# A change to a kernel

A Trainium2 kernel in raw Bass. Each change is traced through the code before it is run; then its result is given, and at the end why.

## The inputs

From the reference program:

~~~python
kernel_name = 'mk_flamingo_gated_d1_seqx_r8_66e871'
~~~

The reference program's inputs, by name, type and shape:

~~~text
x: float32 [8, 256, 128]
ctx_1024: float32 [8, 64, 128]
g_xattn: float32 [1]
g_ffn: float32 [1]
L0_xattn_Wq: float32 [128, 128]
L0_xattn_bq: float32 [128]
L0_xattn_Wk: float32 [128, 128]
L0_xattn_bk: float32 [128]
L0_xattn_Wv: float32 [128, 128]
L0_xattn_bv: float32 [128]
L0_xattn_Wo: float32 [128, 128]
L0_xattn_bo: float32 [128]
L0_ffn_w_router: float32 [128, 8]
L0_ffn_w1: float32 [8, 128, 512]
L0_ffn_b1: float32 [8, 512]
L0_ffn_w2: float32 [8, 512, 128]
L0_ffn_b2: float32 [8, 128]
~~~

## The kernel

This version passes the check below. Parts that the changes do not touch are left out, as marked.

~~~python
import concourse.bass as bass
import numpy as np
from concourse import mybir
from contextlib import ExitStack
F32 = mybir.dt.float32
BF16 = mybir.dt.bfloat16
I32 = mybir.dt.int32
U32 = mybir.dt.uint32
ALU = mybir.AluOpType
ACT = mybir.ActivationFunctionType
AX = mybir.AxisListType
P = 128
B, S, D = 8, 256, 128
N = 64
HEADS = 16
HD = D // HEADS
TOPK = 32
E_N = 8
F = 512
FC = F // P
TILES = B * S // P
PAIRS = HEADS // 2
VW = 2 * HD + 2
SCALE = float(HD) ** -0.5
NEG = -3.0e38
DROP = -float(2 ** 100)
HN = N // 2
HALF = TOPK // 2
DROPPED = P * HEADS * (N - TOPK)
EPS = 1e-5
# ... lines 31 to 37 stand in the diff
C_UPTO = C_EDGE + CT
C_UNIT = C_UPTO + E_N * E_N
C_BEFORE = C_UNIT + UNITS
C_W = C_BEFORE + P
LOOPS = ((4, 8), (10, 14))
FIRST_UNITS = 10
def build(nc, t):
    ctx = ExitStack()
    with ctx:
        def sb(name, shape, dt=F32):
            return ctx.enter_context(nc.sbuf_tensor(name, shape, dt))
        def ps(name, shape):
            return ctx.enter_context(nc.psum_tensor(name, shape, F32))
        def sem(name):
            return ctx.enter_context(nc.semaphore(name))
        x_all = sb("x_all", [P, TILES, D])
        const = sb("const", [P, C_W])
        ident = const[:, C_ID:C_ID + P]
# ... lines 56 to 60 left out
        ones_row = sb("ones_row", [1, P])
        ones_col = sb("ones_col", [P, 1])
# ... lines 63 to 66 left out
        wo = sb("wo", [P, D])
# ... lines 68 to 71 left out
        bv_row = sb("bv_row", [1, D])
        bo_row = sb("bo_row", [1, D])
        gates = sb("gates", [P, 2])
        tg = sb("tg", [P, 2])
        k_t = sb("k_t", [P, B, N])
        kb = sb("kb", [P, B, HEADS, N])
# ... lines 78 to 81 left out
        xn = sb("xn", [P, 2, D])
        xn_t = sb("xn_t", [P, 2, P])
# ... lines 84 to 90 stand in the diff
        limit = sb("limit", [P, HEADS])
        row_max = sb("row_max", [P, 2, HEADS])
        z_sb = sb("z_sb", [P, 2, PAIRS, P])
        drop = sb("drop", [P, 2, HEADS, N], BF16)
        count = sb("count", [P, 1])
        count_all = sb("count_all", [1, 1], I32)
        work = sb("work", [P, HEADS, N])
        work8 = sb("work8", [P, HEADS, 8])
        drop_id = sb("drop_id", [P, P], BF16)
        p_t = sb("p_t", [P, PAIRS, P])
        rden = sb("rden", [P, HEADS])
        cn = sb("cn", [P, D])
        c_t = sb("c_t", [P, P])
# ... lines 104 to 117 left out
        share_all = sb("share_all", [P, TILES])
        chosen = sb("chosen", [P, TILES, E_N], BF16)
        before = sb("before", [P, P], BF16)
        ones_bf = sb("ones_bf", [P, P], BF16)
        full = sb("full", [P, E_N, CT])
        n_units = sb("n_units", [P, E_N])
        upto = sb("upto", [P, E_N, E_N])
        last_unit = sb("last_unit", [P, E_N])
        first_unit = sb("first_unit", [P, E_N])
        place = sb("place", [P, CT, E_N])
        place_own = sb("place_own", [P, CT, E_N])
        slot_f = sb("slot_f", [P, CT])
        slot = sb("slot", [P, CHUNKS, CT], U32)
        past = sb("past", [1, UNITS, E_N])
# ... lines 132 to 144 stand in the diff
        ps_y01 = [ps(f"ps_y{i}", [P, 512]) for i in range(2)]
        ps_y = [b[:, 0:D] for b in ps_y01]
        ps_rank = ps_y01[0][:, D:D + CT * E_N].rearrange("p (t e) -> p t e", e=E_N)
        ps_total = ps_y01[0][:, D + CT * E_N:D + (CT + 1) * E_N]
        ps_front = ps("ps_front", [P, 512])
        ps_xt, ps_q, ps_xs = ps_front[:, 0:128], ps_front[:, 128:256], ps_front[:, 256:384]
        ps_att = ps("ps_att", [P, 512])
        ps_pv = ps_att[:, 0:PAIRS * VW].rearrange("p (j v) -> p j v", v=VW)
        ps_c = ps_x2 = ps_att[:, 144:272]
        ps_o = ps_att[:, 272:400]
        ps_l = ps_att[:, 400:408]
        ps_count = ps_att[0:1, 408:409]
        x_first, x_rest = sem("x_first"), sem("x_rest")
        w_q, w_kv, w_late, w_moe, consts_in = sem("w_q"), sem("w_kv"), sem("w_late"), sem("w_moe"), sem("consts_in")
        consts_set, gate_ready = sem("consts_set"), sem("gate_ready")
        k_mm, k_ready, kb_zero, kb_ready = sem("k_mm"), sem("k_ready"), sem("kb_zero"), sem("kb_ready")
        v_mm, vb_zero, v_ready = sem("v_mm"), sem("vb_zero"), sem("v_ready")
        st1_raw, st1, var1, rsq1, r1 = sem("st1_raw"), sem("st1"), sem("var1"), sem("rsq1"), sem("r1")
        xn_ready, xt_mm, xt_ready, q_mm, q_ready = sem("xn_ready"), sem("xt_mm"), sem("xt_ready"), sem("q_mm"), sem("q_ready")
        s_mm, s_ready = sem("s_mm"), sem("s_ready")
        paired, max_ready, negated = sem("paired"), sem("max_ready"), sem("negated")
        found, removed = sem("found"), sem("removed")
        crossed, limit_ready, drop_ready, z_ready = sem("crossed"), sem("limit_ready"), sem("drop_ready"), sem("z_ready")
        count_mm, count_read, drop_ok = sem("count_mm"), sem("count_read"), sem("drop_ok")
        drop_id_set, p_mm, pt_ready = sem("drop_id_set"), sem("p_mm"), sem("pt_ready")
        pv_mm, rden_ready, cn_ready, c_mm, ct_ready, o_mm = sem("pv_mm"), sem("rden_ready"), sem("cn_ready"), sem("c_mm"), sem("ct_ready"), sem("o_mm")
        x1_ready = sem("x1_ready")
        st2_raw, st2, var2, rsq2, r2 = sem("st2_raw"), sem("st2"), sem("var2"), sem("rsq2"), sem("r2")
        xn2_kept = sem("xn2_kept")
        xn2_ready, x2_mm, x2_ready, l_mm = sem("xn2_ready"), sem("x2_mm"), sem("x2_ready"), sem("l_mm")
        top_ready, dl_ready, el_ready, idx_ready = sem("top_ready"), sem("dl_ready"), sem("el_ready"), sem("idx_ready")
        share_a, idxf_ready, share_ready, chosen_ready = sem("share_a"), sem("idxf_ready"), sem("share_ready"), sem("chosen_ready")
# ... lines 177 to 233 stand in the diff
            return k is None or k - lag >= n
        @block.sync
        def _(sp):
            sp.dma_start(x_all[:, 0:2, :], t["x"][:, 0:2, :]).then_inc(x_first, 16)
            sp.dma_start(const[:], t["const"]).then_inc(consts_in, 16)
            sp.dma_start(wq[:], t["wq"]).then_inc(w_q, 16)
            sp.dma_start(bq[:], t["bq"]).then_inc(w_q, 16)
            sp.dma_start(x_all[:, 2:TILES, :], t["x"][:, 2:TILES, :]).then_inc(x_rest, 16)
            sp.wait_ge(zeros_set, 1)
# ... lines 243 to 282 stand in the diff
            nc.gpsimd.memset(ones_row[:], 1.0).then_inc(consts_set, 1)
            nc.gpsimd.memset(half_neg[:], -0.5).then_inc(consts_set, 1)
            nc.gpsimd.memset(ones_col[:], 1.0).then_inc(consts_set, 1)
# ... lines 286 to 301 left out
                nc.gpsimd.tensor_scalar(r_[:, 1:2], mv_[:, 0:1], r_[:, 0:1], -1.0, ALU.mult, ALU.mult).then_inc(r_sem, 1)
            def spread_keys(b):
# ... lines 304 to 314 stand in the diff
            def gather(ch):
                pool.wait_ge(y_out, 16 * UNITS * (ch + 1))
# ... lines 317 to 323 stand in the diff
                    spread_keys(0)
                if has(kk, 0):
                    pool.wait_ge(max_ready, k + 1)
                    if later(kk, 0, 2):
                        pool.wait_ge(p_mm, k - 1)
                    nc.gpsimd.tensor_tensor(z_sb[:, par].rearrange("p j (h n) -> p (j h) n", h=2), s_sb[:, par],
                                            row_max[:, par].unsqueeze(2).to_broadcast([P, HEADS, N]),
                                            ALU.subtract).then_inc(z_ready, 1)
                if has(kk, 2):
# ... lines 333 to 338 stand in the diff
                    for b in range(1, B):
                        spread_keys(b)
# ... lines 341 to 349 stand in the diff
        def _(act):
            act.dma_start(wk[:], t["wk"]).then_inc(w_kv, 16)
# ... lines 352 to 355 left out
            act.dma_start(gates[:], t["gates"]).then_inc(w_late, 16)
            act.dma_start(wo[:], t["wo"]).then_inc(w_late, 16)
            act.dma_start(bo_row[:], t["bo"]).then_inc(w_late, 16)
            act.dma_start(wr[:], t["wr"]).then_inc(w_late, 16)
            for free_two in (xs_ready, h_ready, y_ready):
                act.sem_inc(free_two, 2)
            def norm(xin, r_, out, r_sem, n, out_sem):
                act.wait_ge(r_sem, n + 1)
                nc.scalar.activation(out, xin, ACT.Identity, scale=r_[:, 0:1], bias=r_[:, 1:2]).then_inc(out_sem, 1)
# ... lines 365 to 409 stand in the diff
                if att:
                    act.wait_ge(p_mm, k)
                    if later(kk, 1, 1):
# ... lines 413 to 419 stand in the diff
                    act.wait_ge(c_mm, k)
# ... lines 421 to 438 stand in the diff
                    nc.scalar.activation(xn_t[:, par, :], ps_xt, ACT.Copy).then_inc(xt_ready, 1)
                    if kk == -2:
# ... lines 441 to 446 stand in the diff
                    for hh in range(2):
                        rows = slice(64 * hh, 64 * hh + 64)
                        src = ps_p[rows, :, :].rearrange("p b (j h d) -> p b j h d", h=2, d=HD)[:, :, :, hh, :]
                        nc.scalar.activation(vb[rows, :, :, hh * HD:hh * HD + HD], src, ACT.Copy).then_inc(v_ready, 1)
                    act.wait_ge(w_late, 64)
# ... lines 452 to 454 left out
            nc.scalar.activation(k_t[:], ps_s[:, 0:8, :], ACT.Identity, bias=bk[:]).then_inc(k_ready, 1)
            run(step, -2, TILES + 2)(act)
            act.wait_ge(y_out, 16 * UNITS)
# ... lines 458 to 473 stand in the diff
                nc.vector.tensor_copy(work[:], s_sb[:, par])
                with dve.Fori(0, TOPK // 8):
                    dve.drain()
                    for h in range(HEADS):
                        nc.vector.max(work8[:, h, :], work[:, h, :])
                    dve.drain()
                    for h in range(HEADS):
                        nc.vector.match_replace(work[:, h, :], work8[:, h, :], work[:, h, :], NEG)
                dve.drain()
                nc.vector.tensor_scalar(drop[:, par], work[:], NEG, None, ALU.is_gt)
                dve.drain()
            def check_ties(k, par, kk):
                if not has(kk, 1):
                    return
                nxt = (par + 1) % 2
                dve.wait_ge(count_read, k)
# ... lines 490 to 493 left out
                dve.sem_inc(drop_ok, 1)
            def dispatch(ch):
                p0 = 10 * ch + 1
                dve.wait_ge(rank_mm, ch + 1)
                nc.vector.tensor_tensor(full[:], ps_total.unsqueeze(2).to_broadcast([P, E_N, CT]),
                                        edges.unsqueeze(1).to_broadcast([P, E_N, CT]), ALU.is_gt).then_inc(plan, 1)
                dve.wait_ge(plan, p0)
                nc.vector.tensor_reduce(n_units[:], full[:], AX.X, ALU.add).then_inc(plan, 1)
                dve.wait_ge(plan, p0 + 1)
                nc.vector.tensor_tensor(upto[:], n_units[:].unsqueeze(1).to_broadcast([P, E_N, E_N]),
                                        upto_mask.rearrange("p (a b) -> p a b", b=E_N), ALU.mult).then_inc(plan, 1)
                dve.wait_ge(plan, p0 + 2)
                nc.vector.tensor_reduce(last_unit[:], upto[:], AX.X, ALU.add).then_inc(plan, 1)
                dve.wait_ge(plan, p0 + 3)
                nc.vector.tensor_tensor(first_unit[:], last_unit[:], n_units[:], ALU.subtract).then_inc(plan, 1)
                dve.wait_ge(plan, p0 + 4)
                nc.vector.scalar_tensor_tensor(place[:], first_unit[:].unsqueeze(1).to_broadcast([P, CT, E_N]), float(P),
                                               ps_rank, ALU.mult, ALU.add).then_inc(plan, 1)
                dve.wait_ge(plan, p0 + 5)
                nc.vector.tensor_tensor(place_own[:], place[:], chosen[:, ch * CT:ch * CT + CT, :], ALU.mult).then_inc(plan, 1)
                dve.wait_ge(plan, p0 + 6)
                nc.vector.tensor_reduce(slot_f[:], place_own[:], AX.X, ALU.add).then_inc(plan, 1)
                nc.vector.tensor_tensor(past[:], last_unit[0:1, :].unsqueeze(1).to_broadcast([1, UNITS, E_N]),
                                        unit_no[0:1, :].unsqueeze(2).to_broadcast([1, UNITS, E_N]), ALU.is_le).then_inc(plan, 1)
                dve.wait_ge(plan, p0 + 7)
                nc.vector.tensor_copy(slot[:, ch, :], slot_f[:]).then_inc(slot_ready, 1)
                dve.wait_ge(plan, p0 + 8)
                nc.vector.tensor_reduce(expert_f[:], past[:], AX.X, ALU.add).then_inc(plan, 1)
                dve.wait_ge(plan, p0 + 9)
                nc.vector.tensor_scalar(expert[:, ch, :], expert_f[:], float(E_N - 1), None, ALU.min).then_inc(expert_ready, 1)
# ... lines 524 to 550 stand in the diff
                    dve.nop(nofuse=True)
                    nc.vector.max(top8[:], ps_l).then_inc(top_ready, 1)
                    dve.wait_ge(top_ready, k - 1)
                    nc.vector.tensor_scalar(dl[:], top8[:], top8[:, 0:1], None, ALU.subtract).then_inc(dl_ready, 1)
                    nc.vector.max_index(idx8[:], top8[:], ps_l).then_inc(idx_ready, 1)
# ... lines 556 to 562 stand in the diff
                    dve.wait_ge(el_ready, k - 1)
                    nc.vector.reciprocal(share[:], esum[:]).then_inc(share_a, 1)
                    dve.wait_ge(idxf_ready, k - 1)
                    nc.vector.tensor_scalar(chosen[:, bass.ds(k - 2, 1), :].rearrange("p a e -> p (a e)"), iota8, idxf[:],
                                            None, ALU.is_equal).then_inc(chosen_ready, 1)
# ... lines 568 to 576 stand in the diff
                    if kk == 0:
                        dve.wait_ge(x_rest, 16)
                    if later(kk, -2, 2):
                        dve.wait_ge(r1, k + 1)
                    nc.vector.bn_stats(stats[:, par, :], x_all[:, bass.ds(k + 2, 1), :].rearrange("p a d -> p (a d)")
                                       ).then_inc(st1_raw, 1)
                    dve.wait_ge(st1_raw, k + 3)
                    dve.nop(nofuse=True)
                    nc.vector.bn_aggr(mv[:, par, :], stats[:, par, :]).then_inc(st1, 1)
# ... lines 586 to 592 stand in the diff
                    nc.vector.reciprocal(rden[:].rearrange("p (j h) -> p j h", h=2), den).then_inc(rden_ready, 1)
                    dve.wait_ge(rden_ready, k)
                    nc.vector.tensor_tensor(cn[:].rearrange("p (j h d) -> p j h d", h=2, d=HD),
# ... lines 596 to 612 stand in the diff
                        dve.wait_ge(gate_ready, 1)
                    x1 = x1_all[:, bass.ds(k - 1, 1), :].rearrange("p a d -> p (a d)")
                    nc.vector.scalar_tensor_tensor(x1, ps_o, tg[:, 0:1],
                                                   x_all[:, bass.ds(k - 1, 1), :].rearrange("p a d -> p (a d)"),
                                                   ALU.mult, ALU.add).then_inc(x1_ready, 1)
                if sel:
                    dve.wait_ge(limit_ready, k + 1)
                    if later(kk, 0, 2):
                        dve.wait_ge(p_mm, k - 1)
                    if later(kk, 0, 1):
                        dve.wait_ge(count_mm, k)
                    nc.vector.scalar_tensor_tensor(drop[:, par], s_sb[:, par], 0.0,
                                                   limit[:].unsqueeze(2).to_broadcast([P, HEADS, N]),
                                                   ALU.add, ALU.is_le, accum_out=count[:]).then_inc(drop_ready, 1)
# ... lines 627 to 637 left out
            nc.vector.tensor_scalar(drop_id[:], ident, DROP, None, ALU.mult).then_inc(drop_id_set, 1)
            nc.vector.tensor_copy(before[:], const[:, C_BEFORE:C_BEFORE + P]).then_inc(before_set, 1)
            run(step, -2, TILES + 2)(dve)
            dve.wait_ge(chosen_ready, TILES)
            dispatch(1)
            dve.wait_ge(share_ready, TILES)
# ... lines 644 to 646 left out
        def _(pe):
            def unit_rows(u, fronts):
                pe.wait_ge(xs_in[u.slot], u.uses * 16)
                pe.wait_ge(xs_ready, u.n + 2)
                pe.wait_ge(q_ready, fronts)
                nc.tensor.transpose(ps_xs, xs_ring[:, u.slot, :], ident).then_inc(xs_mm, 1)
            def unit_hidden(u):
                pe.wait_ge(w_in[u.slot], u.uses * 16)
# ... lines 655 to 669 stand in the diff
                pe.wait_ge(chosen_ready, CT * (ch + 1))
                pe.wait_ge(before_set, 1)
                own = chosen[:, ch * CT:ch * CT + CT, :]
                nc.tensor.matmul(ps_rank, before[:], own, start=True, stop=False)
                for tt in range(CT - 1):
                    left = CT - 1 - tt
                    nc.tensor.matmul(ps_rank[:, tt + 1:CT, :], ones_bf[:],
                                     own[:, tt:tt + 1, :].to_broadcast([P, left, E_N]), start=False, stop=(left == 1))
                for tt in range(CT):
                    last = nc.tensor.matmul(ps_total, ones_bf[:], own[:, tt, :], start=(tt == 0), stop=(tt == CT - 1))
                last.then_inc(rank_mm, 1)
            def step(k, par, kk, half, units):
                nxt = (par + 1) % 2
                att, rou = has(kk, 1), has(kk, 2)
# ... lines 684 to 692 stand in the diff
                    unit_rows(u[0], fronts)
                if rou:
                    pe.wait_ge(xn2_ready, k - 1)
                    pe.wait_ge(count_read, k if kk is None or kk <= TILES else TILES)
                    nc.tensor.transpose(ps_x2, xn2[:, par, :], ident).then_inc(x2_mm, 1)
                    pe.wait_ge(x2_ready, k - 1)
# ... lines 699 to 706 stand in the diff
                    if kk == 1:
                        pe.wait_ge(drop_id_set, 1)
                    pe.wait_ge(s_ready, (k + 1) if kk is None or kk < TILES else TILES)
                    for j in range(PAIRS):
                        nc.tensor.matmul(ps_p[:, j, :], z_sb[:, nxt, j, :], ident, start=True, stop=False, is_transpose=True)
# ... lines 712 to 719 stand in the diff
                        pe.wait_ge(idx_ready, k - 1)
                    for j in range(PAIRS):
                        last = nc.tensor.matmul(ps_pv[:, j, :], p_t[:, j, :],
# ... lines 723 to 740 stand in the diff
                    if kk == -1:
                        pe.wait_ge(v_ready, 2)
                    if not att and later(kk, -1, 1):
                        pe.wait_ge(s_ready, k + 1)
                    for hh in range(2):
                        last = nc.tensor.matmul(ps_s[:, 8 * hh:8 * hh + 8, :], q_t[:, nxt, :],
# ... lines 747 to 758 stand in the diff
                        pe.wait_ge(q_ready, k + 2)
                    if units:
                        pe.wait_ge(xs_ready, units[-1].n + 3)
                    nc.tensor.transpose(ps_xt, xn[:, par, :], ident).then_inc(xt_mm, 1)
                    pe.wait_ge(xt_ready, k + 3)
# ... lines 764 to 769 stand in the diff
            nc.tensor.matmul(ps_s[:, 0:8, :], wk[:], ctx_t[:, :, 0, :], start=True, stop=True).then_inc(k_mm, 1)
            pe.wait_ge(consts_set, 4)
            pe.wait_ge(k_ready, 1)
            for b in range(B):
                nc.tensor.matmul(ps_p[:, b, :], ctx_t[:, b, :, :].rearrange("p a n -> p (a n)"), wv[:], start=True, stop=False)
                last = nc.tensor.matmul(ps_p[:, b, :], ones_row[:], bv_row[:], start=False, stop=True)
            last.then_inc(v_mm, 1)
            pe.wait_ge(consts_in, 16)
            run(step, -2, TILES + 2)(pe)
            rank(1)
            pe.wait_ge(expert_ready, 2)
            second_chunk(pe, lambda u: unit_rows(u, TILES), unit_hidden, unit_out)
# ... lines 782 to 825 left out
~~~

## The check

Each version is built for the chip and then run in the instruction-level simulator with its race detector on. The run must end, and the outputs must be finite and agree with the reference within bounds. A version can fail by a data race, a semaphore race, a deadlock, NaN or inf, wrong values, a read of memory that it has not written, or a refusal by the build. The simulator fills memory that was never written with NaN and refuses most reads of bytes that still belong to an earlier tile. The race detector takes semaphore waits and drains, with what follows from them, as order. Queue order serves between TensorE's matmuls and transposes, except in the row-tile case below; on another engine it does not order a compute instruction's write after an earlier compute instruction's read, whatever the distance. It also counts as data races, when nothing orders them, two engines on one PSUM bank and 32-partition quadrant, reads included; two matmuls from different row tiles of one tiling mode into one bank and quadrant; and two Pool instructions in which different Q7 cores both read or both write the same 16 partitions, the cores being counted from each operand's start partition. A wait on an engine's compute instruction covers its earlier compute instructions. Most reads of SBUF or PSUM bytes last written under another tensor's name are refused, padding included.

## Change 1, to the kernel above

~~~diff
--- before.py
+++ after.py
@@ -31,7 +31,8 @@
 CHUNKS = 2
 CT = TILES // CHUNKS
 UNITS = CT + E_N - 1
-RING = 4
+RINGS = (4, 5)
+PLACES = ((0, 1, 2, 3), (4, 5, 6, 7, 8))
 WW = 2 * F + FC + D
 C_ID, C_HM, C_IOTA = 0, 128, 144
 C_EDGE = C_IOTA + E_N
@@ -84,7 +85,7 @@
         q_t = sb("q_t", [P, 2, P])
         s_sb = sb("s_sb", [P, 2, HEADS, N])
         hi = sb("hi", [P, HEADS, HN])
-        pairs = sb("pairs", [P, 2 * HEADS, HN])
+        pairs = sb("pairs", [P, 2, 2 * HEADS, HN])
         rest = sb("rest", [P, 2 * HEADS, HN])
         ranks = sb("ranks", [P, 2 * HEADS, HALF])
         cross = sb("cross", [P, HEADS, HALF])
@@ -132,13 +133,12 @@
         expert_f = sb("expert_f", [1, UNITS])
         expert = sb("expert", [1, CHUNKS, UNITS], I32)
         zeros = sb("zeros", [P, D])
-        w_ring = sb("w_ring", [P, RING, WW])
-        xs_ring = sb("xs_ring", [P, RING, D])
+        w_ring = sb("w_ring", [P, sum(RINGS), WW])
+        xs_ring = sb("xs_ring", [P, sum(RINGS), D])
         xs_t = sb("xs_t", [P, 2, P])
         h_t = sb("h_t", [P, 2, FC, P])
         y_all = sb("y_all", [P, UNITS, D])
         y_back = sb("y_back", [P, CHUNKS, CT, D])
-        o_sb = sb("o_sb", [P, CHUNKS, CT, D])
         ps_s = ps("ps_s", [P, HEADS, N])
         ps_p = ps_s[:].rearrange("p (j h) n -> p j (h n)", h=2)
         ps_h = [ps(f"ps_h{i}", [P, FC, P]) for i in range(2)]
@@ -177,57 +177,50 @@
         rank_mm, plan = sem("rank_mm"), sem("plan")
         slot_ready, expert_ready, scattered, cleared = sem("slot_ready"), sem("expert_ready"), sem("scattered"), sem("cleared")
         zeros_set, before_set = sem("zeros_set"), sem("before_set")
-        w_in = [sem(f"w_in{i}") for i in range(RING)]
-        xs_in = [sem(f"xs_in{i}") for i in range(RING)]
+        w_in = [sem(f"w_in{i}") for i in range(sum(RINGS))]
+        xs_in = [sem(f"xs_in{i}") for i in range(sum(RINGS))]
         xs_mm, xs_ready, h_mm, h_ready, y_mm, y_ready = (sem("xs_mm"), sem("xs_ready"), sem("h_mm"), sem("h_ready"),
                                                         sem("y_mm"), sem("y_ready"))
         y_out, out_ready, stored = sem("y_out"), sem("out_ready"), sem("stored")
-        y_in = [sem(f"y_in{ch}") for ch in range(CHUNKS)]
+        y_in = [[sem(f"y_in{ch}_{tt}") for tt in range(CT)] for ch in range(CHUNKS)]
         block = ctx.enter_context(nc.Block())
         class Unit:
-            def __init__(self, chunk, j, slot, turn):
-                self.chunk, self.j, self.slot = chunk, j, slot
-                self.n = j + chunk * UNITS
-                self.uses = turn + 1 + chunk * len(range(slot, UNITS, RING))
+            def __init__(self, chunk, turn, r, even=0):
+                self.chunk, self.slot, self.uses = chunk, PLACES[chunk][r], turn + 1
+                self.j = turn * RINGS[chunk] + r
+                self.n = self.j + chunk * UNITS
+                self.par = even if type(turn) is not int else self.n % 2
+        def unit(chunk, j):
+            return Unit(chunk, j // RINGS[chunk], j % RINGS[chunk])
         def run(step_of, first, last):
             def go(eng):
                 def peeled(k):
                     j = 2 * (k - FIRST_UNITS)
-                    js = range(j, UNITS if k == TILES else j + 2) if FIRST_UNITS <= k <= TILES else ()
-                    step_of(k, k % 2, k, k // 2, [Unit(0, j, j % RING, j // RING) for j in js])
+                    js = range(j, UNITS if k == TILES + 1 else j + 2) if FIRST_UNITS <= k else ()
+                    step_of(k, k % 2, k, k // 2, [unit(0, j) for j in js])
                 k = first
                 for a, b in LOOPS:
                     for k in range(k, min(a, last)):
                         peeled(k)
                     with eng.Fori(a // 2, b // 2) as i:
                         for par in range(2):
-                            slots = range(2 * par, 2 * par + 2) if a >= FIRST_UNITS else ()
+                            cs = range(2 * (par - FIRST_UNITS), 2 * (par - FIRST_UNITS) + 2) if a >= FIRST_UNITS else ()
                             step_of(i * 2 + par, par, None, i,
-                                    [Unit(0, i * 4 - 2 * FIRST_UNITS + u, u, i - FIRST_UNITS // 2) for u in slots])
+                                    [Unit(0, i + c // RINGS[0], c % RINGS[0], c % 2) for c in cs])
                     k = b
                 for k in range(k, last):
                     peeled(k)
             return go
         def second_chunk(eng, rows, hidden, out):
-            def unit(j):
-                return Unit(1, j, j % RING, j // RING)
-            rows(unit(0))
-            rows(unit(1))
-            hidden(unit(0))
-            turns = (UNITS - 2) // RING
-            with eng.Fori(0, turns) as i:
-                def in_turn(j):
-                    return Unit(1, i * RING + j, j % RING, i + j // RING)
-                for j in range(RING):
-                    rows(in_turn(j + 2))
-                    hidden(in_turn(j + 1))
-                    out(in_turn(j))
-            for j in range(turns * RING, UNITS):
+            rows(unit(1, 0))
+            rows(unit(1, 1))
+            hidden(unit(1, 0))
+            for j in range(UNITS):
                 if j + 2 < UNITS:
-                    rows(unit(j + 2))
+                    rows(unit(1, j + 2))
                 if j + 1 < UNITS:
-                    hidden(unit(j + 1))
-                out(unit(j))
+                    hidden(unit(1, j + 1))
+                out(unit(1, j))
         def has(k, lag):
             return k is None or 0 <= k - lag < TILES
         def later(k, lag, n):
@@ -243,40 +236,46 @@
             for ch in range(CHUNKS):
                 sp.dma_start(t["xs"][ch].rearrange("(j p) d -> p j d", p=P),
                              zeros[:].unsqueeze(1).to_broadcast([P, UNITS, D])).then_inc(cleared, 16)
-            def load(u):
-                e = sp.value_load(expert[0:1, u.chunk, bass.ds(u.j, 1)], min_val=0, max_val=E_N - 1)
+            def unit_expert(u):
+                return sp.value_load(expert[0:1, u.chunk, bass.ds(u.j, 1)], min_val=0, max_val=E_N - 1)
+            def load_weights(u, e):
                 sp.dma_start(w_ring[:, u.slot, :], t["w"][bass.ds(e, 1), :, :].rearrange("a p n -> (a p) n")
                              ).then_inc(w_in[u.slot], 16)
+            def load_rows(u):
                 sp.dma_start(xs_ring[:, u.slot, :], t["xs"][u.chunk][bass.ds(u.j * P, P), :]).then_inc(xs_in[u.slot], 16)
-            def store_then_load(u, more):
+            def first_loads(ch):
+                sp.wait_ge(expert_ready, ch + 1)
+                for r in range(RINGS[ch]):
+                    load_weights(unit(ch, r), unit_expert(unit(ch, r)))
+                sp.wait_ge(scattered, 16 * CT * (ch + 1))
+                for r in range(RINGS[ch]):
+                    load_rows(unit(ch, r))
+            def store_then_load(u, ahead):
+                if ahead:
+                    e = unit_expert(ahead)
                 sp.wait_ge(y_ready, u.n + 3)
                 sp.dma_start(t["ys"][u.chunk][bass.ds(u.j * P, P), :],
                              y_all[:, bass.ds(u.j, 1), :].rearrange("p a d -> p (a d)")).then_inc(y_out, 16)
-                if more:
-                    load(Unit(u.chunk, u.j + RING, u.slot, 0))
-            def first_loads(ch):
-                sp.wait_ge(expert_ready, ch + 1)
-                sp.wait_ge(scattered, 16 * CT * (ch + 1))
-                for j in range(RING):
-                    load(Unit(ch, j, j, 0))
+                if ahead:
+                    load_weights(ahead, e)
+                    load_rows(ahead)
+            def stores_and_loads(ch):
+                ring = RINGS[ch]
+                turns = (UNITS - ring) // ring
+                with sp.Fori(0, turns) as i:
+                    for r in range(ring):
+                        store_then_load(Unit(ch, i, r), Unit(ch, i + 1, r))
+                for j in range(turns * ring, UNITS):
+                    store_then_load(unit(ch, j), unit(ch, j + ring) if j + ring < UNITS else None)
             first_loads(0)
-            with sp.Fori(LOOPS[1][0] // 2, LOOPS[1][1] // 2) as i:
-                for u in range(RING):
-                    store_then_load(Unit(0, i * RING - 2 * FIRST_UNITS + u, u, 0), True)
-            for j in range(2 * (LOOPS[1][1] - FIRST_UNITS), UNITS):
-                store_then_load(Unit(0, j, j % RING, 0), j + RING < UNITS)
+            stores_and_loads(0)
             first_loads(1)
-            turns = (UNITS - RING) // RING
-            with sp.Fori(0, turns) as i:
-                for u in range(RING):
-                    store_then_load(Unit(1, i * RING + u, u, 0), True)
-            for j in range(turns * RING, UNITS):
-                store_then_load(Unit(1, j, j % RING, 0), j + RING < UNITS)
+            stores_and_loads(1)
             for ch in range(CHUNKS):
-                for tt in range(CT):
-                    sp.wait_ge(out_ready, ch * CT + tt + 1)
-                    sp.dma_start(t["out"][:, ch * CT + tt, :], o_sb[:, ch, tt, :]).then_inc(stored, 16)
-            sp.wait_ge(stored, 16 * TILES)
+                for tt in range(0, CT, 2):
+                    sp.wait_ge(out_ready, ch * CT + tt + 2)
+                    sp.dma_start(t["out"][:, ch * CT + tt:ch * CT + tt + 2, :], y_back[:, ch, tt:tt + 2, :]).then_inc(stored, 16)
+            sp.wait_ge(stored, 16 * TILES // 2)
         @block.gpsimd
         def _(pool):
             nc.gpsimd.memset(zeros[:], 0.0).then_inc(zeros_set, 1)
@@ -304,11 +303,11 @@
                 nc.gpsimd.tensor_tensor(kb[:, b, :, :], k_t[:, b, :].unsqueeze(1).to_broadcast([P, HEADS, N]),
                                         head_mask.unsqueeze(2).to_broadcast([P, HEADS, N]),
                                         ALU.mult).then_inc(kb_ready, 1)
-            def scatter(ch):
+            def scatter(ch, tiles):
                 pool.wait_ge(cleared, 16 * CHUNKS)
                 pool.wait_ge(slot_ready, ch + 1)
                 pool.wait_ge(xn2_kept, CT * (ch + 1))
-                for tt in range(CT):
+                for tt in tiles:
                     nc.gpsimd.indirect_dma_start(
                         t["xs"][ch], bass.IndirectOffsetOnAxis(slot[:, ch, tt:tt + 1], 0),
                         xn2_all[:, ch * CT + tt, :], None).then_inc(scattered, 16)
@@ -317,7 +316,7 @@
                 for tt in range(CT):
                     nc.gpsimd.indirect_dma_start(
                         y_back[:, ch, tt, :], None, t["ys"][ch],
-                        bass.IndirectOffsetOnAxis(slot[:, ch, tt:tt + 1], 0)).then_inc(y_in[ch], 16)
+                        bass.IndirectOffsetOnAxis(slot[:, ch, tt:tt + 1], 0)).then_inc(y_in[ch][tt], 16)
             def step(k, par, kk, half, units):
                 if kk == -2:
                     pool.wait_ge(k_ready, 1)
@@ -333,6 +332,8 @@
                     pool.wait_ge(xn2_ready, k - 1)
                     nc.gpsimd.tensor_copy(xn2_all[:, bass.ds(k - 2, 1), :].rearrange("p a d -> p (a d)"), xn2[:, par, :]
                                           ).then_inc(xn2_kept, 1)
+                if kk == CT + 1:
+                    scatter(0, range(CT // 2))
                 if has(kk, -2):
                     rsqrt(st1, var1, rsq1, r1, mv[:, par, :], rstd[:, par, :], k + 2)
                 if kk == -2:
@@ -341,9 +342,9 @@
                 if has(kk, 1):
                     rsqrt(st2, var2, rsq2, r2, mv2[:], rstd2[:], k - 1)
                 if kk == CT + 1:
-                    scatter(0)
+                    scatter(0, range(CT // 2, CT))
             run(step, -2, TILES + 2)(pool)
-            scatter(1)
+            scatter(1, range(CT))
             gather(0)
             gather(1)
         @block.scalar
@@ -365,45 +366,33 @@
             def unit_rows(u):
                 act.wait_ge(xs_mm, u.n + 1)
                 act.wait_ge(h_mm, u.n + 1)
-                nc.scalar.activation(xs_t[:, u.slot % 2, :], ps_xs, ACT.Copy).then_inc(xs_ready, 1)
+                nc.scalar.activation(xs_t[:, u.par, :], ps_xs, ACT.Copy).then_inc(xs_ready, 1)
             def unit_hidden(u):
                 act.wait_ge(h_mm, u.n + 3)
                 act.wait_ge(y_mm, u.n + 1)
                 for c in range(FC):
-                    last = nc.scalar.activation(h_t[:, u.slot % 2, c, :], ps_h[u.slot % 2][:, c, :], ACT.Relu,
+                    last = nc.scalar.activation(h_t[:, u.par, c, :], ps_h[u.par][:, c, :], ACT.Relu,
                                                 bias=w_ring[:, u.slot, 2 * F + c:2 * F + c + 1])
                 last.then_inc(h_ready, 1)
             def unit_out(u):
                 act.wait_ge(y_mm, u.n + 3)
-                nc.scalar.activation(y_all[:, bass.ds(u.j, 1), :].rearrange("p a d -> p (a d)"), ps_y[u.slot % 2], ACT.Copy
+                nc.scalar.activation(y_all[:, bass.ds(u.j, 1), :].rearrange("p a d -> p (a d)"), ps_y[u.par], ACT.Copy
                                      ).then_inc(y_ready, 1)
             def step(k, par, kk, half, units):
                 nxt = (par + 1) % 2
                 sel, att, rou = has(kk, 0), has(kk, 1), has(kk, 2)
                 u = units + [None] * (3 - len(units))
-                if att:
-                    act.wait_ge(count_mm, k)
-                    if later(kk, 1, 1):
-                        act.wait_ge(drop_ok, k - 1)
-                    nc.scalar.activation(count_all[:], ps_count, ACT.Copy).then_inc(count_read, 1)
                 if u[0]:
                     unit_rows(u[0])
                 if rou:
                     if later(kk, 2, 1):
                         act.wait_ge(xn2_kept, k - 2)
                     norm(x1_all[:, bass.ds(k - 2, 1), :], rstd2, xn2[:, par, :], r2, k - 2, xn2_ready)
-                if sel:
-                    act.wait_ge(paired, 2 * k + 1)
-                    if later(kk, 0, 1):
-                        act.wait_ge(found, 4 * k)
-                    nc.scalar.activation(pairs[:, HEADS:2 * HEADS, :], hi[:], ACT.Copy, scale=-1.0).then_inc(negated, 1)
                 if rou:
                     act.wait_ge(x2_mm, k - 1)
                     nc.scalar.activation(xn2_t[:], ps_x2, ACT.Copy).then_inc(x2_ready, 1)
                 if u[0]:
                     unit_hidden(u[0])
-                if u[1]:
-                    unit_rows(u[1])
                 if rou:
                     act.wait_ge(dl_ready, k - 1)
                     nc.scalar.activation(el[:], dl[:], ACT.Exp, accum_out=esum[:]).then_inc(el_ready, 1)
@@ -413,7 +402,13 @@
                         act.wait_ge(pv_mm, k - 1)
                     nc.scalar.activation(p_t[:], ps_p, ACT.Exp, scale=SCALE).then_inc(pt_ready, 1)
                 if u[1]:
-                    unit_hidden(u[1])
+                    unit_rows(u[1])
+                if has(kk, -1):
+                    act.wait_ge(s_mm, k + 2)
+                    if later(kk, -1, 2):
+                        act.wait_ge(z_ready, k)
+                        act.wait_ge(drop_ok, k)
+                    nc.scalar.activation(s_sb[:, nxt], ps_s[:], ACT.Copy).then_inc(s_ready, 1)
                 if u[0]:
                     unit_out(u[0])
                 if att:
@@ -421,18 +416,6 @@
                     if later(kk, 1, 1):
                         act.wait_ge(o_mm, k - 1)
                     nc.scalar.activation(c_t[:], ps_c, ACT.Copy).then_inc(ct_ready, 1)
-                if has(kk, -1):
-                    act.wait_ge(s_mm, k + 2)
-                    if later(kk, -1, 2):
-                        act.wait_ge(z_ready, k)
-                        act.wait_ge(drop_ok, k)
-                    nc.scalar.activation(s_sb[:, nxt], ps_s[:], ACT.Copy).then_inc(s_ready, 1)
-                if u[1]:
-                    unit_out(u[1])
-                if u[2]:
-                    unit_rows(u[2])
-                    unit_hidden(u[2])
-                    unit_out(u[2])
                 if has(kk, -2):
                     norm(x_all[:, bass.ds(k + 2, 1), :], rstd[:, par, :], xn[:, par, :], r1, k + 2, xn_ready)
                     act.wait_ge(xt_mm, k + 3)
@@ -441,6 +424,24 @@
                         act.wait_ge(w_q, 32)
                     act.wait_ge(q_mm, k + 3)
                     nc.scalar.activation(q_t[:, par, :], ps_q, ACT.Identity, bias=bq[:]).then_inc(q_ready, 1)
+                if has(kk, -1):
+                    act.wait_ge(paired, 2 * k + 3)
+                    if later(kk, -1, 2):
+                        act.wait_ge(removed, 2 * k)
+                    nc.scalar.activation(pairs[:, nxt, HEADS:2 * HEADS, :], hi[:], ACT.Copy, scale=-1.0).then_inc(negated, 1)
+                if u[1]:
+                    unit_hidden(u[1])
+                if sel:
+                    act.wait_ge(count_mm, k + 1)
+                    if later(kk, 0, 1):
+                        act.wait_ge(drop_ok, k)
+                    nc.scalar.activation(count_all[:], ps_count, ACT.Copy).then_inc(count_read, 1)
+                if u[1]:
+                    unit_out(u[1])
+                if u[2]:
+                    unit_rows(u[2])
+                    unit_hidden(u[2])
+                    unit_out(u[2])
                 if kk == -2:
                     act.wait_ge(v_mm, 1)
                     act.wait_ge(vb_zero, 3)
@@ -458,16 +459,16 @@
             second_chunk(act, unit_rows, unit_hidden, unit_out)
         @block.vector
         def _(dve):
-            def find(k, r, side):
-                src = rest if r else pairs
+            def find(k, par, r, side):
+                src = rest[:] if r else pairs[:, par]
                 for g in range(side * HEADS, side * HEADS + HEADS):
                     last = nc.vector.max(ranks[:, g, 8 * r:8 * r + 8], src[:, g, :])
                 last.then_inc(found, 1)
-            def remove(k, side):
+            def remove(k, par, side):
                 dve.wait_ge(found, 4 * k + 1 + side)
                 dve.nop(nofuse=True)
                 for g in range(side * HEADS, side * HEADS + HEADS):
-                    last = nc.vector.match_replace(rest[:, g, :], ranks[:, g, 0:8], pairs[:, g, :], NEG)
+                    last = nc.vector.match_replace(rest[:, g, :], ranks[:, g, 0:8], pairs[:, par, g, :], NEG)
                 last.then_inc(removed, 1)
             def drop_exactly(par):
                 dve.drain()
@@ -524,27 +525,16 @@
             def combine(ch):
                 for tt in range(CT):
                     tile = ch * CT + tt
-                    if tt == 0:
-                        dve.wait_ge(y_in[ch], 16 * CT)
-                    nc.vector.scalar_tensor_tensor(o_sb[:, ch, tt, :], y_back[:, ch, tt, :], share_all[:, tile:tile + 1],
+                    dve.wait_ge(y_in[ch][tt], 16)
+                    nc.vector.scalar_tensor_tensor(y_back[:, ch, tt, :], y_back[:, ch, tt, :], share_all[:, tile:tile + 1],
                                                    x1_all[:, tile, :], ALU.mult, ALU.add).then_inc(out_ready, 1)
             def step(k, par, kk, half, units):
                 nxt = (par + 1) % 2
                 sel, att, rou, fr = has(kk, 0), has(kk, 1), has(kk, 2), has(kk, -2)
                 if sel:
-                    dve.wait_ge(s_ready, k + 1)
-                    if later(kk, 0, 1):
-                        dve.wait_ge(negated, k)
-                    nc.vector.tensor_tensor(hi[:], s_sb[:, par, :, 0:HN], s_sb[:, par, :, HN:N], ALU.max).then_inc(paired, 1)
-                    nc.vector.tensor_tensor(pairs[:, 0:HEADS, :], s_sb[:, par, :, 0:HN], s_sb[:, par, :, HN:N], ALU.min
-                                            ).then_inc(paired, 1)
-                    dve.wait_ge(paired, 2 * k + 1)
-                    if later(kk, 0, 2):
-                        dve.wait_ge(z_ready, k - 1)
-                    nc.vector.tensor_reduce(row_max[:, par], hi[:], AX.X, ALU.max).then_inc(max_ready, 1)
                     dve.wait_ge(paired, 2 * k + 2)
                     dve.nop(nofuse=True)
-                    find(k, 0, 0)
+                    find(k, par, 0, 0)
                 check_ties(k, par, kk)
                 if rou:
                     dve.wait_ge(l_mm, k - 1)
@@ -556,7 +546,7 @@
                 if sel:
                     dve.wait_ge(negated, k + 1)
                     dve.nop(nofuse=True)
-                    find(k, 0, 1)
+                    find(k, par, 0, 1)
                 if rou:
                     dve.wait_ge(idx_ready, k - 1)
                     nc.vector.tensor_copy(idxf[:], idx8[:, 0:1]).then_inc(idxf_ready, 1)
@@ -568,9 +558,11 @@
                     dve.wait_ge(share_a, k - 1)
                     nc.vector.tensor_scalar(share_all[:, bass.ds(k - 2, 1)], share[:], tg[:, 1:2], None, ALU.mult
                                             ).then_inc(share_ready, 1)
+                if kk == CT + 1:
+                    dispatch(0)
                 if sel:
-                    remove(k, 0)
-                    remove(k, 1)
+                    remove(k, par, 0)
+                    remove(k, par, 1)
                 if fr:
                     if kk == -2:
                         dve.wait_ge(x_first, 16)
@@ -586,7 +578,7 @@
                 if sel:
                     dve.wait_ge(removed, 2 * k + 1)
                     dve.nop(nofuse=True)
-                    find(k, 1, 0)
+                    find(k, par, 1, 0)
                 if att:
                     dve.wait_ge(pv_mm, k)
                     den = ps_pv[:, :, 2 * HD:VW]
@@ -596,17 +588,28 @@
                                             ps_pv[:, :, 0:2 * HD].rearrange("p j (h d) -> p j h d", h=2),
                                             rden[:].rearrange("p (j h) -> p j h", h=2).unsqueeze(3).to_broadcast([P, PAIRS, 2, HD]),
                                             ALU.mult).then_inc(cn_ready, 1)
-                if kk == CT + 1:
-                    dispatch(0)
                 if sel:
                     dve.wait_ge(removed, 2 * k + 2)
                     dve.nop(nofuse=True)
-                    find(k, 1, 1)
+                    find(k, par, 1, 1)
                     dve.wait_ge(found, 4 * k + 4)
                     nc.vector.scalar_tensor_tensor(cross[:], ranks[:, HEADS:2 * HEADS, :], -1.0, ranks[:, 0:HEADS, :],
                                                    ALU.mult, ALU.min).then_inc(crossed, 1)
+                if has(kk, -1):
+                    low, high = s_sb[:, nxt, :, 0:HN], s_sb[:, nxt, :, HN:N]
+                    dve.wait_ge(s_ready, k + 2)
+                    if later(kk, -1, 1):
+                        dve.wait_ge(negated, k + 1)
+                    nc.vector.tensor_tensor(hi[:], low, high, ALU.max).then_inc(paired, 1)
+                if sel:
                     dve.wait_ge(crossed, k + 1)
                     nc.vector.tensor_reduce(limit[:], cross[:], AX.X, ALU.max).then_inc(limit_ready, 1)
+                if has(kk, -1):
+                    nc.vector.tensor_tensor(pairs[:, nxt, 0:HEADS, :], low, high, ALU.min).then_inc(paired, 1)
+                    dve.wait_ge(paired, 2 * k + 3)
+                    if later(kk, -1, 2):
+                        dve.wait_ge(z_ready, k)
+                    nc.vector.tensor_reduce(row_max[:, nxt], hi[:], AX.X, ALU.max).then_inc(max_ready, 1)
                 if att:
                     dve.wait_ge(o_mm, k)
                     if kk == 1:
@@ -655,15 +658,15 @@
                 pe.wait_ge(h_ready, u.n + 1)
                 pe.wait_ge(xs_ready, u.n + 3)
                 for c in range(FC):
-                    last = nc.tensor.matmul(ps_h[u.slot % 2][:, c, :], w_ring[:, u.slot, c * P:c * P + P],
-                                            xs_t[:, u.slot % 2, :], start=True, stop=True)
+                    last = nc.tensor.matmul(ps_h[u.par][:, c, :], w_ring[:, u.slot, c * P:c * P + P],
+                                            xs_t[:, u.par, :], start=True, stop=True)
                 last.then_inc(h_mm, 1)
             def unit_out(u):
                 pe.wait_ge(y_ready, u.n + 1)
                 pe.wait_ge(h_ready, u.n + 3)
-                y = ps_y[u.slot % 2]
+                y = ps_y[u.par]
                 for c in range(FC):
-                    nc.tensor.matmul(y, h_t[:, u.slot % 2, c, :], w_ring[:, u.slot, F + c * D:F + c * D + D],
+                    nc.tensor.matmul(y, h_t[:, u.par, c, :], w_ring[:, u.slot, F + c * D:F + c * D + D],
                                      start=(c == 0), stop=False)
                 nc.tensor.matmul(y, ones_row[:], w_ring[0:1, u.slot, 2 * F + FC:WW], start=False, stop=True).then_inc(y_mm, 1)
             def rank(ch):
@@ -684,9 +687,6 @@
                 att_batch, next_batch = (half - 1 + par, half + par) if kk is None else ((kk - 1) // 2, (kk + 1) // 2)
                 fronts = k + 2 if kk is None else min(kk + 2, TILES)
                 u = units + [None] * (3 - len(units))
-                if att:
-                    pe.wait_ge(drop_ready, k)
-                    nc.tensor.matmul(ps_count, count[:], ones_col[:], start=True, stop=True).then_inc(count_mm, 1)
                 if u[0]:
                     if kk == FIRST_UNITS:
                         pe.wait_ge(expert_ready, 1)
@@ -699,8 +699,6 @@
                     nc.tensor.matmul(ps_l, xn2_t[:], wr[:], start=True, stop=True).then_inc(l_mm, 1)
                 if u[0]:
                     unit_hidden(u[0])
-                if u[1]:
-                    unit_rows(u[1], fronts)
                 if att:
                     pe.wait_ge(drop_ok, k)
                     pe.wait_ge(z_ready, k)
@@ -712,8 +710,10 @@
                         last = nc.tensor.matmul(ps_p[:, j, :], drop[:, nxt, 2 * j:2 * j + 2, :].rearrange("p h n -> p (h n)"),
                                                 drop_id[:], start=False, stop=True)
                     last.then_inc(p_mm, 1)
+                if kk == CT + 1:
+                    rank(0)
                 if u[1]:
-                    unit_hidden(u[1])
+                    unit_rows(u[1], fronts)
                 if att:
                     pe.wait_ge(pt_ready, k)
                     if later(kk, 1, 1):
@@ -723,18 +723,6 @@
                                                 vb[:, bass.ds(att_batch, 1), j, :].rearrange("p a v -> p (a v)"),
                                                 start=True, stop=True)
                     last.then_inc(pv_mm, 1)
-                if kk == CT + 1:
-                    rank(0)
-                if u[0]:
-                    unit_out(u[0])
-                if att:
-                    pe.wait_ge(cn_ready, k)
-                    nc.tensor.transpose(ps_c, cn[:], ident).then_inc(c_mm, 1)
-                    pe.wait_ge(ct_ready, k)
-                    if kk == 1:
-                        pe.wait_ge(w_late, 64)
-                    nc.tensor.matmul(ps_o, c_t[:], wo[:], start=True, stop=False)
-                    nc.tensor.matmul(ps_o, ones_row[:], bo_row[:], start=False, stop=True).then_inc(o_mm, 1)
                 if has(kk, -1):
                     pe.wait_ge(q_ready, k + 2)
                     pe.wait_ge(kb_ready, B if kk is None or kk > 1 else next_batch + 1)
@@ -747,12 +735,16 @@
                                                 kb[:, bass.ds(next_batch, 1), 8 * hh:8 * hh + 8, :].rearrange("p a h n -> p (a h n)"),
                                                 start=True, stop=True)
                     last.then_inc(s_mm, 1)
-                if u[1]:
-                    unit_out(u[1])
-                if u[2]:
-                    unit_rows(u[2], fronts)
-                    unit_hidden(u[2])
-                    unit_out(u[2])
+                if u[0]:
+                    unit_out(u[0])
+                if att:
+                    pe.wait_ge(cn_ready, k)
+                    nc.tensor.transpose(ps_c, cn[:], ident).then_inc(c_mm, 1)
+                    pe.wait_ge(ct_ready, k)
+                    if kk == 1:
+                        pe.wait_ge(w_late, 64)
+                    nc.tensor.matmul(ps_o, c_t[:], wo[:], start=True, stop=False)
+                    nc.tensor.matmul(ps_o, ones_row[:], bo_row[:], start=False, stop=True).then_inc(o_mm, 1)
                 if has(kk, -2):
                     pe.wait_ge(xn_ready, k + 3)
                     if later(kk, -2, 1):
@@ -764,6 +756,17 @@
                     if kk == -2:
                         pe.wait_ge(w_q, 32)
                     nc.tensor.matmul(ps_q, wq[:], xn_t[:, par, :], start=True, stop=True).then_inc(q_mm, 1)
+                if u[1]:
+                    unit_hidden(u[1])
+                if has(kk, 0):
+                    pe.wait_ge(drop_ready, k + 1)
+                    nc.tensor.matmul(ps_count, count[:], ones_col[:], start=True, stop=True).then_inc(count_mm, 1)
+                if u[1]:
+                    unit_out(u[1])
+                if u[2]:
+                    unit_rows(u[2], fronts)
+                    unit_hidden(u[2])
+                    unit_out(u[2])
             pe.sem_inc(h_mm, 2)
             pe.sem_inc(y_mm, 2)
             pe.wait_ge(w_kv, 80)
~~~

### Trace

**Step 1: inventory.**
- Constants: `RING` becomes `RINGS = (4, 5)` with separate slots (`PLACES`) per chunk.
- Buffers: `pairs` gains a parity dimension; `w_ring` and `xs_ring` grow from 4 to 9 slots; `o_sb` goes.
- Semaphores: 9 each of `w_in` and `xs_in`; `y_in` per chunk and tile.
- `Unit`/`run`: parity comes from `n % 2`; unit 14 moves from step 16 to step 17 (`k == TILES + 1`); `second_chunk` is unrolled.
- Sync: weights are loaded before `scattered`; stores come from `y_back` in pairs of tiles.
- Pool: `scatter(0)` is split around `rsqrt`; gathers increment `y_in[ch][tt]`.
- Scalar: `count_all`, `s_sb`, negated pairs and the unit pieces are reordered.
- Vector: `hi`, `pairs`, `row_max` are made one step ahead; `dispatch(0)` is earlier; `combine` writes in place.
- Tensor: the count matmul moves to the end of the step, scores before `ps_o`, `rank(0)` before pv, unit pieces shift.

**Step 2: space and semaphores.** `WW` = 1156, so five slots add 23120 B. `xs_ring` adds 2560 and `pairs` 4096, while `o_sb` gives back 8192: net +21584 B. The printed tensors come to about 195 to 200 KB per partition with estimates for the unseen small ones. The Trainium skill's SBUF page gives about 208 KiB usable (212992 B), so some 13 KB stay free. Semaphores rise by 24 to roughly 120, under the 256 on the core, of which some are reserved.

**Step 3: unit arithmetic.** Loop `i` = 5..6, par 0: c = -20, -19; par 1: c = -18, -17. Since -20//4 = -17//4 = -5, turn = i-5 and r = 0..3. At i=5 that gives j = 0..3, uses 1, par 0,1,0,1. At i=6, j = 4..7, uses 2. Peeled k=14 gives j = 8, 9 with uses 3; k=15 gives 10, 11; k=16 gives 12, 13; k=17 gives `range(14, 15)`, the single unit 14: slot 2, uses 4, par 14 % 2 = 0. Chunk 1 starts at n=15, par 1, so parity alternates across chunks. Slots 4..8 have fresh semaphores, so uses = turn+1 is right.

**Step 4: Sync loads.** Chunk 0: turns = 11//4 = 2, stores 0..7 while loading 4..11; then 8..14, loading 12, 13, 14. Chunk 1: turns = 10//5 = 2, stores 0..9 while loading 5..14; then 10..14. Is a slot overwritten while used? `sp.wait_ge(y_ready, u.n + 3)` counts the two initial increments, so unit n's output copy has finished, and with it the matmuls and the bias read. Early weights need only `expert_ready`; rows still wait for `scattered` 128 or 256. Chunk 1's scatters follow `rank(1)`, which PE issues after unit 14, so they cannot fill chunk 0's count.

**Step 5: output.** `dve.wait_ge(y_in[ch][tt], 16)` is the full count of the one gather on that semaphore. The in-place operation uses the same element pattern for input and output. Stores wait `out_ready` for both tiles; eight stores give 128, which equals `16 * TILES // 2`.

**Step 6: count in bank `ps_att`.** The count matmul of tile k waits `drop_ready` k+1. Vector's drop follows its read of `ps_o`, so that wait covers the read. Scalar reads it at `count_mm` k+1, after `drop_ok` k. The next step's `ps_x2` write waits `count_read` for that value. At k=1, with no routing, pv waits `pt_ready` 1, and Scalar's `p_t` follows its step-0 count read. At k=17 the `ps_x2` write waits `xn2_ready` 16, which descends from the `x1` of tile 15. No open pair is left in this bank.

**Step 7: `ps_s`/`ps_p`.** PE writes `ps_p`, waits `pt_ready` before pv, then writes scores. Next step's transposes wait `s_ready` k+1, which this step's copy supplies. `s_sb[:, nxt]` is overwritten after `z_ready` k and `drop_ok` k; the latter descends from tile k-1's drop through `count_read`.

**Step 8: pairs one step ahead.** Step k writes `hi` for tile k+1 after `negated` k+1 (Scalar's read of tile k). The older read by `row_max` precedes finds whose `found` Vector has waited on, so it is covered. The same parity of `pairs` was last read by the removes of tile k-1, and Vector has waited for `removed` 2k. Scalar's half waits `removed` 2k itself. `row_max` waits `z_ready` k.

**Step 9: can the reordering hang?** At step 9 Vector makes `chosen` for tile 7, then dispatches after `rank_mm`. PE reaches `rank(0)` after the transposes, needing `z_ready` 9 and `drop_ok` 9, both earlier on their engines. Pool's first half waits `slot_ready` 1, then runs on. In a unit step, PE goes rows, hidden, rows, out, hidden, out, and Scalar follows the same order. No cycle appears.

**Step 10: the other tenant of the `ps_y` bank.** `ps_rank` and `ps_total` lie in `ps_y01[0]`, the bank of `ps_y[0]`. For chunk 0, `rank(0)` runs at step 9, before any unit, and unit 0 waits `expert_ready` 1, which covers Vector's reads. For chunk 1, what separates `rank(1)` from the last use of `ps_y[0]`? That use is unit 14, par 0.
- PE in step 17: rows(14), x2, `ps_l`, hidden(14), out(14) with `then_inc(y_mm, 1)`. Attention, score, front and count blocks are absent (17-1 = 16 is out of range), and `u[1]` is None.
- Then `rank(1)`: `pe.wait_ge(chosen_ready, CT * (ch + 1))`, `pe.wait_ge(before_set, 1)`, and the matmul into `ps_rank`.
- Scalar in step 17: rows(14), norm, `x2_ready`, hidden(14), `el_ready`, then `unit_out`: `act.wait_ge(y_mm, u.n + 3)` and the read of `ps_y[0]` into `y_all`.

**Step 11: does anything order that read before rank?** `chosen_ready` 16 on Vector follows `el_ready` 16, but Scalar issues `el` before its unit 14 output copy, so that wait does not cover the copy. `before_set` is an early Vector increment. PE's `h_ready` 17 wait also predates the copy. The wait that would cover it, `y_ready` 17, stands only in later unit code and on Sync. Before the change unit 14 finished in step 16, and PE's step-17 `x2_ready` wait covered its copy; moving it to step 17 removes that cover. So Scalar's read and PE's write of one bank, all four quadrants, are unordered. The PSUM page of the Trainium skill says a TensorE write and a ScalarE read collide even at disjoint columns.

**Step 12: weighing.** Loads, space, counts and waits elsewhere close. The finding rests on printed lines and holds on every schedule: the copy starts only on out(14)'s `y_mm`, rank follows out(14) on the PE queue, and nothing orders the two. The forecast is a data race on bank `ps_y0` between `rank(1)` and the unit 14 copy.

Verdict before the run: it fails with a data race (chance of passing: 5 in 100).

### Result

The version failed with a data race.

~~~text
PsumBankConflict: PSUM bank conflict (core 0): Activation READ(ps_y0) and the earlier PE WRITE(ps_y0) both use PSUM bank 4, partitions 0-31, and nothing orders them: the earlier instruction is PE instruction #743 and engine Activation is only synchronized with PE instructions through #727.
Prior Instruction I-5897 :  PE Matmult out=[dt.float32@ps_y0_set+192:[[512, 128], [1, 8]]] in=[dt.bfloat16@chosen_set+120:[[128, 128], [1, 8]], dt.bfloat16@ones_bf_set:[[128, 128], [1, 128]]] start_tensor_calc=False stop_tensor_calc=True tile_size=(128, 128) tile_position=(0, 0)  update:S[rank_mm]++1
Current Instruction I-1772 : ACT Activation wait:S[y_mm]>=17 out=[dt.float32@y_all_set+1792:[[1920, 128], [1, 128]]] in=[dt.float32@ps_y0_set:[[512, 128], [1, 128]], 0, 1, 0] func=ActivationFunctionType.Copy  update:S[y_ready]++1
~~~

## Trying a fix

Steps 10 and 11 found it: PE #743, the `ps_total` matmul with `rank_mm`, against the unit 14 copy waiting `y_mm` 17, with Activation ordered only through #727. PE must wait `y_ready` 17 before `rank(1)`; no other printed place shows the slip.

~~~diff
--- before.py
+++ after.py
@@ -780,4 +780,5 @@
             pe.wait_ge(consts_in, 16)
             run(step, -2, TILES + 2)(pe)
+            pe.wait_ge(y_ready, UNITS + 2)
             rank(1)
             pe.wait_ge(expert_ready, 2)
~~~

`y_ready` starts at 2 and gains one per unit, so 17 means that the copy of unit 14 has read `ps_y[0]`; the rank matmuls then follow it. The wait cannot hang: the copy needs only `out(14)` and routing work already issued, none of it behind `rank(1)`. No space or semaphore is added. The remaining risk is a second fault in the second chunk or the output stores that this one hid. Chance of passing: 88 in 100.

The patched version passed the check.

The run confirms that waiting for `y_ready` 17 before `rank(1)` removes the race and that nothing else in the check was hidden behind it. The patched version was not run on a chip. The patch cures the fault: it gives up only the overlap of the second ranking with the copy of unit 14, and leaves every part of the change in place.

## Why change 1 failed

The rule stands in the check: two engines on one PSUM bank and 32-partition quadrant, reads included, are a data race when nothing orders them; by the Trainium skill's PSUM page a TensorE write that meets a Scalar read in one bank and quadrant is a hardware error, even at disjoint columns. In the passing kernel unit 14 ended in step 16, so PE's step-17 wait `pe.wait_ge(x2_ready, k - 1)` was for a Scalar instruction that follows its copy; the change puts the copy behind that instruction. On a chip the collision could give wrong data and status 1004 (not run).

The trace in hindsight. The forecast of the trace was right. Steps 10 and 11 decided it and hold: the shared bank, the move of unit 14 to step 17, and the waits that leave its copy uncovered.

Two details of the trace need care. Step 7 counts `s_ready` k+1 by the next step's k; by this step's k it is k+2. In step 10, unit 0 waits for `expert_ready` 1 through other waits, Sync's loads and `xs_in` among them: PE's own wait under `if kk == FIRST_UNITS` is never built, because the kernel's step with k = 10 stands in a loop, where `kk` is None. The order that step 10 claims for chunk 0 still holds.

Since the patched version differs from the failing one by one wait and passes, the doubts of steps 2 to 9 over space, semaphore count, reordering and hangs are settled for the check, not for a chip.

To carry over. When a unit of work moves to another step, list the waits that used to cover its last copy, and check that the next use by another engine of any PSUM bank and quadrant it shares is still ordered after that copy, directly or through other waits, and not only after the matmul before it.
